# Rework of the residual-plus-output-bias buffer in the FFN phase: where the Vector engine computes it and how the last stage waits for it

A Trainium2 kernel in raw Bass, reviewed for correctness before it was run.

## The reference

~~~python
import numpy as np
import jax
import jax.numpy as jnp
def _softmax(x, axis=-1):
    return jax.nn.softmax(x, axis=axis)
def _gelu(x):
    return jax.nn.gelu(x, approximate=True)
def _silu(x):
    return jax.nn.silu(x)
def _sigmoid(x):
    return jax.nn.sigmoid(x)
def _layernorm(x, axis=-1, eps=1e-05):
    m = jnp.mean(x, axis=axis, keepdims=True)
    v = jnp.var(x, axis=axis, keepdims=True)
    return (x - m) / jnp.sqrt(v + eps)
def _scatter_add(tgt, idx, src, axis=0):
    return tgt.at[idx].add(src)
def _segment_sum(src, seg, n):
    return jax.ops.segment_sum(src, seg, n)
kernel_name = 'mk_metaformer_d1_conv_nhwc768_r4_41262d'
def setup_inputs(seed: int=0):
    np.random.seed(seed)
    _w = jnp.asarray
    def _rec_inputs():
        import jax
        import jax.numpy as jnp
        _gk = jax.random.key(seed)
        x = -0.0005963 + 1.001 * jax.random.normal(jax.random.fold_in(_gk, 1), (4, 32, 32, 192), jnp.float32)
        return x
    x = _rec_inputs()
    def _L0_conv_setup():
        import jax, jax.numpy as jnp
        import numpy as np
        B, H, W, C = (4, 32, 32, 192)
        NH = 12
        HD = C // NH
        def _get_rel_pos(q_size, k_size, rel_pos):
            q_coords = jnp.arange(q_size)[:, None] * max(k_size / q_size, 1.0)
            k_coords = jnp.arange(k_size)[None, :] * max(q_size / k_size, 1.0)
            rel = (q_coords - k_coords + (k_size - 1) * max(q_size / k_size, 1.0)).astype(jnp.int32)
            return rel_pos[rel]
        key = jax.random.key(seed)
        ks = jax.random.split(key, 12)
        s = 1.0 / np.sqrt(C)
        return {'hidden_states': jax.random.normal(ks[0], (B, H, W, C), jnp.float32), 'Wq': jax.random.normal(ks[1], (C, C), jnp.float32) * s, 'bq': jax.random.normal(ks[2], (C,), jnp.float32) * 0.02, 'Wk': jax.random.normal(ks[3], (C, C), jnp.float32) * s, 'bk': jax.random.normal(ks[4], (C,), jnp.float32) * 0.02, 'Wv': jax.random.normal(ks[5], (C, C), jnp.float32) * s, 'bv': jax.random.normal(ks[6], (C,), jnp.float32) * 0.02, 'Wp': jax.random.normal(ks[7], (C, C), jnp.float32) * s, 'bp': jax.random.normal(ks[8], (C,), jnp.float32) * 0.02, 'rel_h': jax.random.normal(ks[9], (2 * H - 1, HD), jnp.float32) * 0.02, 'rel_w': jax.random.normal(ks[10], (2 * W - 1, HD), jnp.float32) * 0.02}
    _L0_conv_all = _L0_conv_setup()
    _L0_conv_in = {k: v for k, v in _L0_conv_all.items() if k in ('Wq', 'bq', 'Wk', 'bk', 'Wv', 'bv', 'Wp', 'bp', 'rel_h', 'rel_w')}
    del _L0_conv_all
    def _L0_ffn_setup():
        import jax, jax.numpy as jnp
        import numpy as np
        QN, QP = (-8, 7)
        def round_pass(x):
            return x + jax.lax.stop_gradient(jnp.round(x) - x)
        def _quant_act(x, alpha_a):
            a = alpha_a.mean()
            return round_pass(jnp.clip(x / a, QN, QP))
        def _quant_w(w, alpha_w):
            return round_pass(jnp.clip(w / alpha_w[:, None], QN, QP))
        key = jax.random.key(seed)
        ks = jax.random.split(key, 9)
        B, S, D, H = (16, 256, 192, 768)
        def unif(k, shape):
            return jax.random.uniform(k, shape, jnp.float32, 0.02, 0.1)
        return {'x0': jax.random.normal(ks[0], (B, S, D), jnp.float32), 'w1': jax.random.normal(ks[1], (H, D), jnp.float32) * 0.02, 'b1': jax.random.normal(ks[2], (H,), jnp.float32) * 0.02, 'alpha_w1': unif(ks[3], (H,)), 'alpha_a1': unif(ks[4], (D,)), 'w2': jax.random.normal(ks[5], (D, H), jnp.float32) * 0.02, 'b2': jax.random.normal(ks[6], (D,), jnp.float32) * 0.02, 'alpha_w2': unif(ks[7], (D,)), 'alpha_a2': unif(ks[8], (H,))}
    _L0_ffn_all = _L0_ffn_setup()
    _L0_ffn_in = {k: v for k, v in _L0_ffn_all.items() if k in ('w1', 'b1', 'alpha_w1', 'alpha_a1', 'w2', 'b2', 'alpha_w2', 'alpha_a2')}
    del _L0_ffn_all
    return {'x': x, 'L0_conv_Wq': _L0_conv_in['Wq'], 'L0_conv_bq': _L0_conv_in['bq'], 'L0_conv_Wk': _L0_conv_in['Wk'], 'L0_conv_bk': _L0_conv_in['bk'], 'L0_conv_Wv': _L0_conv_in['Wv'], 'L0_conv_bv': _L0_conv_in['bv'], 'L0_conv_Wp': _L0_conv_in['Wp'], 'L0_conv_bp': _L0_conv_in['bp'], 'L0_conv_rel_h': _L0_conv_in['rel_h'], 'L0_conv_rel_w': _L0_conv_in['rel_w'], 'L0_ffn_w1': _L0_ffn_in['w1'], 'L0_ffn_b1': _L0_ffn_in['b1'], 'L0_ffn_alpha_w1': _L0_ffn_in['alpha_w1'], 'L0_ffn_alpha_a1': _L0_ffn_in['alpha_a1'], 'L0_ffn_w2': _L0_ffn_in['w2'], 'L0_ffn_b2': _L0_ffn_in['b2'], 'L0_ffn_alpha_w2': _L0_ffn_in['alpha_w2'], 'L0_ffn_alpha_a2': _L0_ffn_in['alpha_a2']}
def reference(x, L0_conv_Wq, L0_conv_bq, L0_conv_Wk, L0_conv_bk, L0_conv_Wv, L0_conv_bv, L0_conv_Wp, L0_conv_bp, L0_conv_rel_h, L0_conv_rel_w, L0_ffn_w1, L0_ffn_b1, L0_ffn_alpha_w1, L0_ffn_alpha_a1, L0_ffn_w2, L0_ffn_b2, L0_ffn_alpha_w2, L0_ffn_alpha_a2):
    import jax
    import jax.numpy as jnp
    def _L0_conv_ref(hidden_states, Wq, bq, Wk, bk, Wv, bv, Wp, bp, rel_h, rel_w):
        import jax, jax.numpy as jnp
        import numpy as np
        B, H, W, C = (4, 32, 32, 192)
        NH = 12
        HD = C // NH
        def _get_rel_pos(q_size, k_size, rel_pos):
            q_coords = jnp.arange(q_size)[:, None] * max(k_size / q_size, 1.0)
            k_coords = jnp.arange(k_size)[None, :] * max(q_size / k_size, 1.0)
            rel = (q_coords - k_coords + (k_size - 1) * max(q_size / k_size, 1.0)).astype(jnp.int32)
            return rel_pos[rel]
        b, h, w, c = hidden_states.shape
        hw = h * w
        x = hidden_states.reshape(b, hw, c)
        def heads(t):
            return t.reshape(b, hw, NH, HD).transpose(0, 2, 1, 3).reshape(b * NH, hw, HD)
        q = heads(x @ Wq + bq)
        k = heads(x @ Wk + bk)
        v = heads(x @ Wv + bv)
        attn = jnp.einsum('bqd,bkd->bqk', q, k) / np.sqrt(HD)
        Rh = _get_rel_pos(h, h, rel_h)
        Rw = _get_rel_pos(w, w, rel_w)
        rq = q.reshape(b * NH, h, w, HD)
        rel_bias_h = jnp.einsum('bhwc,hkc->bhwk', rq, Rh)
        rel_bias_w = jnp.einsum('bhwc,wkc->bhwk', rq, Rw)
        attn = (attn.reshape(b * NH, h, w, h, w) + rel_bias_h[:, :, :, :, None] + rel_bias_w[:, :, :, None, :]).reshape(b * NH, hw, hw)
        attn = jax.nn.softmax(attn, axis=-1)
        out = jnp.einsum('bqk,bkd->bqd', attn, v)
        out = out.reshape(b, NH, h, w, HD).transpose(0, 2, 3, 1, 4).reshape(b, h, w, c)
        return out @ Wp + bp
    def _L0_ffn_ref(x0, w1, b1, alpha_w1, alpha_a1, w2, b2, alpha_w2, alpha_a2):
        import jax, jax.numpy as jnp
        import numpy as np
        QN, QP = (-8, 7)
        def round_pass(x):
            return x + jax.lax.stop_gradient(jnp.round(x) - x)
        def _quant_act(x, alpha_a):
            a = alpha_a.mean()
            return round_pass(jnp.clip(x / a, QN, QP))
        def _quant_w(w, alpha_w):
            return round_pass(jnp.clip(w / alpha_w[:, None], QN, QP))
        xq = _quant_act(x0, alpha_a1)
        wq1 = _quant_w(w1, alpha_w1)
        x1 = jnp.einsum('bsd,hd->bsh', xq, wq1)
        x1 = x1 * alpha_w1 * alpha_a1.mean() + b1
        x1 = jax.nn.gelu(x1, approximate=False)
        x1 = jnp.clip(x1, -10.0, 10.0)
        hq = _quant_act(x1, alpha_a2)
        wq2 = _quant_w(w2, alpha_w2)
        x2 = jnp.einsum('bsh,dh->bsd', hq, wq2)
        x2 = x2 * alpha_w2 * alpha_a2.mean() + b2
        return x2
    def _gn(v, G=32, eps=1e-05):
        B_, H_, W_, C_ = v.shape
        g = v.reshape(B_, H_, W_, G, C_ // G)
        m = jnp.mean(g, axis=(1, 2, 4), keepdims=True)
        s = jnp.var(g, axis=(1, 2, 4), keepdims=True)
        return ((g - m) / jnp.sqrt(s + eps)).reshape(v.shape)
    def _ln_c(v, eps=1e-06):
        m = jnp.mean(v, axis=-1, keepdims=True)
        s = jnp.var(v, axis=-1, keepdims=True)
        return (v - m) / jnp.sqrt(s + eps)
    def _ln_t(v, eps=1e-05):
        m = jnp.mean(v, axis=-1, keepdims=True)
        s = jnp.var(v, axis=-1, keepdims=True)
        return (v - m) / jnp.sqrt(s + eps)
    def _to_tokens(v):
        B_, H_, W_, C_ = v.shape
        return v.reshape(B_, H_ * W_, C_)
    def _from_tokens(t, like):
        return t.reshape(like.shape)
    x = x + _L0_conv_ref(_ln_c(x), L0_conv_Wq, L0_conv_bq, L0_conv_Wk, L0_conv_bk, L0_conv_Wv, L0_conv_bv, L0_conv_Wp, L0_conv_bp, L0_conv_rel_h, L0_conv_rel_w)
    t = _to_tokens(x)
    t = t + _L0_ffn_ref(_ln_t(t), L0_ffn_w1, L0_ffn_b1, L0_ffn_alpha_w1, L0_ffn_alpha_a1, L0_ffn_w2, L0_ffn_b2, L0_ffn_alpha_w2, L0_ffn_alpha_a2)
    x = _from_tokens(t, x)
    return x
_drawn_inputs = setup_inputs
def setup_inputs(seed=0):
    import zlib
    import numpy as np
    out = dict(_drawn_inputs(seed))
    spreads = {}
    factors = {'L0_conv_bq': 23.13,
     'L0_conv_bk': 200.0,
     'L0_conv_rel_h': 8.0,
     'L0_conv_rel_w': 8.0,
     'L0_ffn_b1': 44.136,
     'L0_ffn_alpha_w1': 21.672,
     'L0_ffn_b2': 2.737,
     'L0_ffn_alpha_w2': 22.84,
     'L0_ffn_alpha_a2': 200.0,
     'L0_conv_bp': 2.695,
     'L0_ffn_w1': 8.0,
     'L0_ffn_w2': 8.0}
    for name, (base, spread) in spreads.items():
        noise = np.random.default_rng([zlib.crc32(name.encode()), seed]).standard_normal(out[name].shape)
        drawn = base * np.exp(spread * noise) if base else spread * noise
        out[name] = jnp.asarray(drawn.astype(out[name].dtype))
    for name, factor in factors.items():
        out[name] = (out[name] * factor).astype(out[name].dtype)
    return out
~~~

## The kernel before

This version gave wrong values:

~~~text
output 0 (4, 32, 32, 192): relative error 1.218e+00 (under 2e-2 is asked for); farthest at (2, 0, 6, 170): -3.7197508811950684 for 2.722809314727783
~~~

Parts that the change does not touch are left out, as marked.

~~~python
from contextlib import ExitStack
import concourse.bass as bass
from concourse import mybir
F32 = mybir.dt.float32
F16 = mybir.dt.float16
BF16 = mybir.dt.bfloat16
ALU = mybir.AluOpType
ACT = mybir.ActivationFunctionType
AX_X = mybir.AxisListType.X
P = 128
BATCH, GRID, C = 4, 32, 192
SEQ = GRID * GRID
TOKENS = BATCH * SEQ
NH = 12
HD = C // NH
QUAD = 4
NQUAD = NH // QUAD
QC = QUAD * HD
UNITS = BATCH * NQUAD
REL = 2 * GRID - 1
HALF = C // 2
GROUP = 512
TILES = GROUP // P
GROUPS = TOKENS // GROUP
HID = 768
HT = HID // P
KT = SEQ // P
SLOT = 32
PER = 8
CHUNKS = GRID // PER
BLK = GRID // 2
MAGIC = 1.5 * 2.0 ** 23
QN, QP = -8.0, 7.0
def need(eng, sem, value):
    if not isinstance(value, int) or value > 0:
        eng.wait_ge(sem, value)
class Group:
# ... lines 38 to 43 left out
FIRST, LAST = Group(0, 0), Group(GROUPS // 2 - 1, 1)
# ... lines 45 to 47 left out
class Phase:
# ... lines 49 to 55 left out
    def sb(self, name, shape, dt):
        return self.stack.enter_context(self.nc.sbuf_tensor(f"{self.name}_{name}", shape, dt))
    def ps(self, name, shape, dt):
        return self.stack.enter_context(self.nc.psum_tensor(f"{self.name}_{name}", shape, dt))
    def sem(self, name):
        return self.stack.enter_context(self.nc.semaphore(f"{self.name}_{name}"))
# ... lines 62 to 73 left out
class Operands(Keep):
    VARIANTS = 5
    TILE_ORDER = (2, 3, 4, 5, 6, 7, 0, 1)
    VARIANT_OF = (3, 4, 0, 0, 1, 1, 2, 2)
    SEGMENTS = ((3, 0, P), (4, P, P), (0, 2 * P, 2 * P), (1, 4 * P, 2 * P), (2, 6 * P, 2 * P))
    A_AT, MAX_ROW, B_AT = 4 * HD, 4 * HD + 2 * BLK, 4 * HD + 2 * BLK + 2
    N_LOADS = 4 + 4 + 1 + 2 * (4 + 5)
    N_HOT = 5
# ... lines 82 to 133 left out
    def load_hot(self, sp, hot_a, hot_b, ones):
# ... lines 135 to 138 left out
        for at, hot, n in rows:
            sp.dma_start(self.mix_k[0][at:at + n, :, :], hot[0:n, :].unsqueeze(1).to_broadcast([n, QUAD, SEQ])).then_inc(self.hot_out, 16)
    def copy_hot(self, sp):
        sp.wait_ge(self.hot_out, 16 * self.N_HOT)
# ... lines 143 to 147 left out
    def load_qkv(self, sp, image, i):
# ... lines 149 to 152 left out
        for r, part in enumerate((0, 0, 1, 1)):
            src = q_or_k(0, part).unsqueeze(1).to_broadcast([HD, self.VARIANTS, QUAD * SEQ])
            sp.dma_start(self.mix_q[i][r * HD:(r + 1) * HD, :, :, :].rearrange("p v j t -> p v (j t)"), src).then_inc(self.loaded[i], 16)
        for r, part in enumerate((0, 1, 0, 1)):
# ... lines 157 to 159 left out
    def load_bias(self, sp, u, i):
        ROW, COL = 0, 1
        a_parts = ((3, COL, 0), (0, ROW, 0), (1, COL, 0), (2, ROW, BLK))
        b_parts = ((3, ROW, 0), (4, ROW, BLK // 2), (0, COL, BLK), (1, ROW, BLK), (2, COL, BLK))
        for part in range(2):
            for at, n, fill in ((self.A_AT + part * BLK, BLK, a_parts), (self.B_AT + part * (BLK - 1), BLK - 1, b_parts)):
                for variant, t, first in fill:
                    src = self.bias_dram[bass.ds(u, 1), part, t, first * QUAD:(first + n) * QUAD, :]
                    src = src.rearrange("u (r j) q -> (u r) (j q)", j=QUAD)
                    if fill is a_parts and variant == 3:
                        sp.dma_start(self.mix_q[i][at:at + n, 3:5, :, :].rearrange("p v j t -> p v (j t)"),
                                     src.unsqueeze(1).to_broadcast([n, 2, QUAD * SEQ])).then_inc(self.loaded[i], 16)
                        continue
                    sp.dma_start(self.mix_q[i][at:at + n, variant, :, :].rearrange("p j t -> p (j t)"), src).then_inc(self.loaded[i], 16)
class FfnInputs(Keep):
    N_PARAMS = 3 + NH
    def __init__(self, nc, stack, area, x, wp, bp, b1, b2, att_dram):
# ... lines 177 to 183 left out
        rest = area[:, 2 * (x_len + att_len):]
        self.b2_row, self.b1_sb = rest[:, 0:C], rest[:, C:C + HT]
        self.params_in, self.wp_zeroed = self.sem("params_in"), self.sem("wp_zeroed")
        self.x_loaded = [self.sem(f"x_loaded{s}") for s in range(2)]
# ... lines 188 to 190 left out
    def load_biases(self, sp):
        for dst, src in ((self.b2_row, self.b2.partition_broadcast(P)), (self.b1_sb, self.b1)):
            sp.dma_start(dst[:, :], src).then_inc(self.params_in, 16)
    def load_wp(self, sp):
# ... lines 195 to 205 left out
class RelTables(Keep):
# ... lines 207 to 224 left out
    def load(self, sp):
        for t, src in enumerate((self.rel_h, self.rel_w)):
            for part in range(2):
                sp.dma_start(self.rel_rows[t][part * QC:(part + 1) * QC, :], src.unsqueeze(1).to_broadcast([HD, QUAD, REL])).then_inc(self.rel_in, 16)
    def make(self, dve):
        own, own2 = self.own, self.own2
        dve.wait_ge(self.mask_step, 2)
        dve.tensor_reduce(own[:, :], own2[:, :, :].rearrange("p a j -> p j a"), AX_X, ALU.add).then_inc(self.own_made, 1)
        dve.wait_ge(self.rel_in, 16 * 4)
        dve.wait_ge(self.own_made, 1)
# ... lines 235 to 240 left out
    def make_diff(self, pool, c):
# ... lines 242 to 245 left out
        for n in range(PER):
            a = first_row(c) + n
            last = pool.tensor_tensor(out=self.diff[c % CHUNKS][:, n, :].rearrange("p (r h) -> p r h", h=QUAD), in0=rel[:, a:a + GRID, :],
                                      in1=rel[:, a + GRID - 1:a + GRID, :].to_broadcast([P, GRID, QUAD]), op=ALU.subtract)
        last.then_inc(self.diff_done, 1)
    def make_high(self, act, c):
# ... lines 252 to 256 left out
def phase_project(nc, x, wq, bq, wk, bk, wv, bv, tables, ops, prepare, qk_dram, v_dram):
    with Phase(nc, "pr") as ph:
# ... lines 259 to 287 left out
        COL_TABLE_AT = ((1, 2), (GROUPS - 2, 1), (GROUPS - 1, 1), (GROUPS - 1, 2))
# ... lines 289 to 292 left out
        def _(sp):
# ... lines 294 to 308 left out
            def emit(g):
                if not (g.last or g.after(1).last):
                    sp.wait_ge(xn_done, g.n + 1)
                    load(g.after(2))
# ... lines 313 to 329 left out
        def _(pool):
# ... lines 331 to 334 left out
            def inverse_std(g):
                pool.wait_ge(aggr_done, g.n + 1)
                pool.tensor_tensor(out=var_eps[g.s][:, :], in0=meanvar[g.s][:, :, 1], in1=eps[:, :], op=ALU.add).then_inc(eps_done, 1)
                pool.wait_ge(eps_done, g.n + 1)
                pool.tensor_tensor(out=rstd[g.s][:, 0, :], in0=var_eps[g.s][:, :], in1=half_neg[:, :], op=ALU.pow).then_inc(pow_done, 1)
            inverse_std(FIRST)
            tables.make_mask(pool)
            def emit(g):
                if not g.last:
                    inverse_std(g.after(1))
                for c in range(3):
# ... lines 346 to 352 left out
        def _(dve):
            def normalise(g):
# ... lines 355 to 369 left out
                dve.wait_ge(newton, g.n * 3 + 2)
                dve.scalar_tensor_tensor(out=r1, in0=r2, scalar=1.5, in1=r0, op0=ALU.add, op1=ALU.mult).then_inc(newton, 1)
                dve.wait_ge(newton, g.n * 3 + 3)
                need(dve, t_done, g.n - 1)
# ... lines 374 to 388 left out
            def emit(g):
                if not g.last:
                    normalise(g.after(1))
                need(dve, lo_done, (g.n - 1) * 3)
                for c in range(3):
                    dve.wait_ge(qk_done, g.n * 3 + c + 1)
                    dve.tensor_scalar(full[g.s][:, c, :], qk_ps[c][:, :], b_qk[:, c:c + 1], s_qk[:, c:c + 1], ALU.add, ALU.mult).then_inc(f32_done, 1)
                dve.wait_ge(v_done, g.n + 1)
                need(dve, stored[g.s], g.it * (16 * per_group))
                for t in range(TILES):
                    last = dve.tensor_tensor(v_st[g.s][:, t, :, 0:HD], v_ps[:, t, 0:C].rearrange("p (h d) -> p h d", d=HD),
                                             b_v[:, :].rearrange("p (h d) -> p h d", d=HD), ALU.add)
                last.then_inc(v_out, 1)
                if g.first:
# ... lines 403 to 406 left out
        def _(act):
# ... lines 408 to 412 left out
            def emit(g):
                need(act, stored[g.s], g.it * (16 * per_group))
                for c in range(3):
                    act.wait_ge(f32_done, g.n * 3 + c + 1)
                    act.activation(parts[g.s][:, c, 0, :], full[g.s][:, c, :], ACT.Copy).then_inc(hi_done, 1)
                    if c == 0 and not g.last:
                        take_turned(g.after(1))
                if g.first:
# ... lines 421 to 424 left out
        def _(pe):
# ... lines 426 to 435 left out
            def emit(g):
                pe.wait_ge(xt_ready, g.n + 1)
                for c in range(3):
# ... lines 439 to 441 left out
                    last.then_inc(qk_done, 1)
                if not g.last:
                    turn(g.after(1))
                need(pe, v_out, g.n)
# ... lines 446 to 450 left out
def phase_rel_bias(nc, tables, bias_dram, ops, prepare):
    RING = 3
    TURN_AFTER = 4
    with Phase(nc, "rb") as ph:
# ... lines 455 to 491 left out
        def _(pe):
            for i, (quad, t) in enumerate(work):
                q = q_parts[quad][:, :, :].rearrange("p b (R C r c) -> p b R C r c", R=2, C=2, r=BLK)
                for ch in range(chunks):
# ... lines 496 to 499 left out
                    for j in range(PER):
                        at = ch * PER + j
                        rhs = q[:, :, at // BLK, :, at % BLK, :] if t == 0 else q[:, :, :, at // BLK, :, at % BLK]
                        for part in range(2):
                            last = pe.matmul(b_ps[k % RING][:, j, :, :], tables.tab[t][:, part, GRID - 1 - at, :], rhs, start=(part == 0), stop=(part == 1))
# ... lines 505 to 557 left out
def phase_attention(nc, ops, ffn_in, out_dram):
    STEPS = 2 * KT
    LAG = 2
    PRING = 4
    PIECES = QUAD * KT * 2
    PER_STEP = PIECES // STEPS
    LEAD = 3
    RING = 3
    with Phase(nc, "at") as ph:
        mix_q, mix_k, v_u, ident, ident16, sum_pick = ops.mix_q, ops.mix_k, ops.v_u, ops.ident, ops.ident16, ops.sum_pick
        MAX_ROW, TILE_ORDER = ops.MAX_ROW, ops.TILE_ORDER
# ... lines 569 to 596 left out
        BEFORE_FIRST = Unit(-1, -1, -1)
# ... lines 598 to 603 left out
        JOIN_AT, TURN_AT = {}, {}
# ... lines 605 to 608 left out
        O_AT = (LAG - 1, KT + LAG - 1)
        SUMS_AT = (O_AT[0] + 1, O_AT[1] + 1)
        SPREAD_AT = (SUMS_AT[0] + 1, SUMS_AT[1] + 1)
        BEFORE, AFTER = (0, 1, 1, 2, 2), 3
# ... lines 613 to 640 left out
        def wait_bank(pe, unit, *use):
            (kind, i), lag = before_of[use]
            if kind == "piece" and not (unit.last and lag == 0 and i >= PIECES):
                need(pe, reduced, (unit.u - lag) * PIECES + i + 1)
            if kind == "half":
                need(pe, norm_done, (unit.u - lag) * 2 + 1 - i)
            if kind == "maxima" and not (unit.last and lag == 0 and i < QUAD):
                need(pe, max_in, rows_in(unit.u - lag if i >= QUAD else unit.u - lag + 1, i))
            if unit.last and lag == 0 and (kind == "piece" and i >= PIECES or kind == "maxima" and i < QUAD):
                pe.wait_ge(reduced, UNITS * PIECES)
                pe.wait_ge(max_in, rows_in(unit.u, QUAD + 1 if use[0] == "maxima" else 2 * QUAD - 1))
        def rows_in(u, i):
            return u * 2 * QUAD + i + 1
        @block.gpsimd
        def _(pool):
            def spread_max(unit, half, pair):
                heads, cols = slice(2 * pair, 2 * pair + 2), slice(half * GROUP, (half + 1) * GROUP)
                rows = mix_q[unit.buf][MAX_ROW:MAX_ROW + 2, :, heads, cols]
                pool.wait_ge(max_in, rows_in(unit.u, half * QUAD + 2 * pair + 1))
                pool.tensor_copy(rows[:, 1:, :, :], rows[:, 0:1, :, :].to_broadcast([2, ops.VARIANTS - 1, 2, GROUP])).then_inc(max_spread, 1)
            ffn_in.clear(pool)
            pool.wait_ge(ffn_in.wp_zeroed, 1)
# ... lines 663 to 665 left out
            def emit(unit):
# ... lines 667 to 672 left out
                spread_max(unit, 1, 1)
                if not unit.last:
                    for pair in range(2):
                        spread_max(unit.after(1), 0, pair)
            each_unit(pool, emit)
        @block.sync
        def _(sp):
# ... lines 680 to 691 left out
            def emit(unit):
                if not unit.first:
                    store(unit.after(-1), 1)
                if not (isinstance(unit.u, int) and unit.u + 2 >= UNITS):
                    need(sp, pv_done, unit.u * STEPS)
                    load(unit.after(2))
# ... lines 698 to 708 left out
        def _(pe):
            def piece(unit, at):
                owner, i = (unit, at) if at < PIECES else (unit.after(1), at - PIECES)
                j, kh = i // (2 * TILES) % QUAD, i % 2
                qt = i // (PIECES // 2) * TILES + i // 2 % TILES
# ... lines 714 to 720 left out
            def turn(unit, half, pair):
                owner = unit if half == 1 else unit.after(1)
                pe.wait_ge(neg_done, (owner.u * 2 + half) * 2 + pair + 1)
                for j in (2 * pair, 2 * pair + 1):
# ... lines 725 to 752 left out
            def sums(unit, half):
                pe.wait_ge(o_out, unit.u * 2 + half + 1)
                need(pe, norm_done, unit.u * 2 + half)
                if not (unit.last and half == 1):
                    wait_bank(pe, unit.after(half), "half", half)
                for t in range(TILES):
                    last = pe.matmul(r_bank("half", half)[:, t * QUAD:(t + 1) * QUAD], o_sb[half][:, t * P:(t + 1) * P], sum_pick[:, :], start=True, stop=True)
                last.then_inc(sums_done, 1)
            def spread(unit, half):
                pe.wait_ge(inv_done, unit.u * 2 + half + 1)
                for t in range(TILES):
                    for j in range(QUAD):
                        at = t * QUAD + j
                        last = pe.matmul(r_bank("half", half)[j * SLOT:(j + 1) * SLOT, t * P:(t + 1) * P],
                                         inv[:, at:at + 1].to_broadcast([P, SLOT]), ident[:, :], start=True, stop=True, tile_position=(0, j * SLOT))
                last.then_inc(spread_done, 1)
            pe.wait_ge(consts, 4)
# ... lines 770 to 779 left out
            def emit(unit):
                nxt = unit.after(1)
                for n in range(STEPS):
                    if n % KT == 2:
                        pe.wait_ge(max_spread, unit.u * 4 + (n // KT + 1) * 2)
                    todo = [at for at in pieces(n) if at < PIECES or not unit.last]
                    if PIECES in todo and unit.first:
                        pe.wait_ge(ops.hot_copied, 32)
# ... lines 788 to 790 left out
                    for half, pair in turned_at(n):
                        if half == 1 or not unit.last:
                            turn(unit, half, pair)
                    for j in range(QUAD):
# ... lines 795 to 801 left out
                    if n >= LAG:
                        weigh(unit, n - LAG)
                    elif not unit.first:
                        weigh(unit.after(-1), STEPS + n - LAG)
                    for at in todo[AFTER:]:
                        piece(unit, at)
                    for half, owner in ((1, None if unit.first else unit.after(-1)), (0, unit)):
                        if owner and n == SUMS_AT[1 - half]:
                            sums(owner, half)
# ... lines 811 to 819 left out
        def _(act):
# ... lines 821 to 826 left out
            def row_max_in(unit, half, pair):
                owner = unit if half == 1 else unit.after(1)
                for j in (2 * pair, 2 * pair + 1):
                    act.wait_ge(max_rowed, rows_in(owner.u, half * QUAD + j))
# ... lines 831 to 836 left out
            def emit(unit):
                for n in range(STEPS):
                    for half, pair in turned_at(n):
                        if half == 1 or not unit.last:
                            row_max_in(unit, half, pair)
                    exps(unit, n)
                    if n == O_AT[0] and not unit.first:
                        take_out(unit.after(-1), 1)
                    if n == O_AT[1]:
# ... lines 846 to 851 left out
        def _(dve):
# ... lines 853 to 856 left out
            def join_max(unit, half, pair):
                owner = unit if half == 1 else unit.after(1)
                rows, count = slice(pair * 2 * TILES, (pair + 1) * 2 * TILES), (owner.u * 2 + half) * 2 + pair + 1
                dve.wait_ge(reduced, owner.u * PIECES + half * (PIECES // 2) + (pair + 1) * (PIECES // 4))
# ... lines 861 to 873 left out
            def step_pieces(unit, n):
                for half, pair in joined_at(n):
                    if half == 1 or not unit.last:
                        join_max(unit, half, pair)
                for at in pieces(n):
                    if at < PIECES or not unit.last:
                        reduce_piece(unit, at)
            for n in range(STEPS):
# ... lines 882 to 887 left out
            def emit(unit):
                for n in range(STEPS):
                    step_pieces(unit, n)
                    for half, owner in ((1, None if unit.first else unit.after(-1)), (0, unit)):
                        if owner and n == SUMS_AT[1 - half]:
                            invert(owner, half)
# ... lines 894 to 899 left out
class Weights(Keep):
# ... lines 901 to 943 left out
    def scales(self, dve):
# ... lines 945 to 947 left out
        link(dve.reciprocal(self.inv_w2[:, :], self.aw2_sb[:, :]))
        link(dve.tensor_reduce(step[:, 0:1], self.aa1_row[:, :], AX_X, ALU.add))
        link(dve.tensor_reduce(step[:, 1:2], self.aa2_row[:, :], AX_X, ALU.add))
        link(dve.tensor_scalar(step[:, 2:3], step[:, 0:1], 1.0 / C, None, ALU.mult))
        link(dve.tensor_scalar(step[:, 3:4], step[:, 1:2], 1.0 / HID, None, ALU.mult))
# ... lines 953 to 955 left out
        for at, edge, limit, op in ((0, 10.0, QP, ALU.min), (1, -10.0, QN, ALU.max)):
            link(dve.tensor_scalar(self.bound[:, at:at + 1], self.inv_a2, edge, MAGIC, ALU.mult, ALU.add))
            link(dve.tensor_scalar(self.bound[:, 2 + at:3 + at], self.bound[:, at:at + 1], MAGIC + limit, None, op))
    def quantise(self, dve, which):
        raw, out, inv = ((self.w1_f, self.w1_q, self.inv_w1), (self.w2_f, self.w2_q, self.inv_w2))[which]
        for i in range(raw.shape[1]):
            last = dve.tensor_scalar(raw[:, i, :], raw[:, i, :], inv[:, i:i + 1], MAGIC, ALU.mult, ALU.add)
        self.chain(dve, last)
        self.chain(dve, dve.tensor_scalar(raw, raw, MAGIC + QP, MAGIC + QN, ALU.min, ALU.max))
        dve.tensor_scalar(out, raw, -MAGIC, None, ALU.add).then_inc(self.quantised, 1)
    def turn(self, pe, which):
        pe.wait_ge(self.quantised, which + 1)
        if which == 0:
            pe.wait_ge(self.ident_made, 1)
            for h in range(2):
                for t in range(HT):
                    last = pe.transpose(self.w_ps[0:HALF, h, t * P:(t + 1) * P], self.w1_q[:, t, h * HALF:(h + 1) * HALF], self.ident[:, :])
        else:
            pe.wait_ge(self.copied, 1)
            for t in range(HT):
# ... lines 976 to 979 left out
    def finish(self, dve, which):
        dve.wait_ge(self.turned, which + 1)
        if which == 0:
            dve.tensor_copy(self.w1_t[:, :, :], self.w_ps[0:HALF, :, 0:HID]).then_inc(self.copied, 1)
        else:
            for i in range(2):
                dve.tensor_copy(self.w2_t[:, 3 * i:3 * i + 3, :],
                                self.w_ps[:, i, 0:HID].rearrange("p (t c) -> p t c", c=256)[:, :, 0:C])
def phase_ffn(nc, ffn_in, wt, out):
    with Phase(nc, "ff") as ph:
        wp_sb, b2_row, b1_sb, x_in, att = ffn_in.wp_sb, ffn_in.b2_row, ffn_in.b1_sb, ffn_in.x_in, ffn_in.att
        params_in, x_loaded, att_loaded, N_PARAMS = ffn_in.params_in, ffn_in.x_loaded, ffn_in.att_loaded, ffn_in.N_PARAMS
        ident = ph.sb("ident", [P, P], BF16)
        magic = ph.sb("magic", [P, 1], F32)
        half_neg = ph.sb("half_neg", [P, TILES], F32)
        eps = ph.sb("eps", [P, TILES], F32)
        y = [ph.sb(f"y{s}", [P, TILES, C], F32) for s in range(2)]
        y_b = [ph.sb(f"y_b{s}", [P, TILES, C], F32) for s in range(2)]
        stats = [ph.sb(f"stats{s}", [P, TILES, 6], F32) for s in range(2)]
        meanvar = [ph.sb(f"meanvar{s}", [P, TILES, 2], F32) for s in range(2)]
        var_eps = [ph.sb(f"var_eps{s}", [P, TILES], F32) for s in range(2)]
        rstd = [ph.sb(f"rstd{s}", [P, 3, TILES], F32) for s in range(2)]
        y_n = ph.sb("y_n", [P, TILES, C], F32)
        y_r = ph.sb("y_r", [P, TILES, C], F32)
        y_q = [ph.sb(f"y_q{s}", [P, TILES, C], BF16) for s in range(2)]
        y_t = [ph.sb(f"y_t{s}", [HALF, 2, GROUP], BF16) for s in range(2)]
        y_i = ph.sb("y_i", [P, TILES, C], BF16)
        lowest = ph.sb("lowest", [P, 1], F32)
        hid = ph.sb("hid", [P, HT, GROUP], F32)
        hid_i = ph.sb("hid_i", [P, HT, GROUP], BF16)
        hid_r = ph.sb("hid_r", [P, HT, GROUP], F32)
        hid_q = [ph.sb(f"hid_q{s}", [P, HT, GROUP], BF16) for s in range(2)]
        ffn = [ph.sb(f"ffn{s}", [P, TILES, C], F32) for s in range(2)]
        res = [ph.sb(f"res{s}", [P, TILES, C], F32) for s in range(2)]
        p_ps = ph.ps("p_ps", [P, TILES, 256], F32)
        t_ps = ph.ps("t_ps", [P, 2, GROUP], BF16)
        h_ps = [ph.ps(f"h_ps{i}", [P, GROUP], F32) for i in range(3)]
        f_ps = ph.ps("f_ps", [P, TILES, 256], F32)
        zeroed, ident_made, pool_consts, magic_made = (ph.sem(n) for n in ("zeroed", "ident_made", "pool_consts", "magic_made"))
        lowest_made = ph.sem("lowest_made")
        stored = [ph.sem(f"stored{s}") for s in range(2)]
        proj_done, y_done, yb_done, stats_done, aggr_done, eps_done, pow_done, newton = (
            ph.sem(n) for n in ("proj_done", "y_done", "yb_done", "stats_done", "aggr_done", "eps_done", "pow_done", "newton"))
        yn_done, yr_done, yi_done, yq_done, t_done, yt_ready = (
            ph.sem(n) for n in ("yn_done", "yr_done", "yi_done", "yq_done", "t_done", "yt_ready"))
        h_done, gelu_done, round_done, bound_done, hq_done = (
            ph.sem(n) for n in ("h_done", "gelu_done", "round_done", "bound_done", "hq_done"))
        f_done, scaled, res_done = (ph.sem(n) for n in ("f_done", "scaled", "res_done"))
        block = ph.block()
        out_v = out.rearrange("(n t p) c -> n p t c", t=TILES, p=P)
        half_h = HT // 2
        @block.sync
        def _(sp):
            def store(g):
                sp.wait_ge(res_done, g.n + 1)
                sp.dma_start(out_v[bass.ds(g.n, 1), :, :, :].rearrange("n p t c -> (n p) t c"), res[g.s][:, :, :]).then_inc(stored[g.s], 16)
            def emit(g):
                if not (g.last or g.after(1).last):
                    sp.wait_ge(y_done, g.n + 1)
                    ffn_in.load(sp, g.after(2))
                if not (g.first or g.after(-1).first):
                    store(g.after(-2))
            each_group(sp, emit)
            store(LAST.after(-1))
            store(LAST)
            for s in range(2):
                sp.wait_ge(stored[s], 16 * (GROUPS // 2))
        @block.gpsimd
        def _(pool):
            make_identity(pool, ident, zeroed, ident_made)
            pool.memset(eps[:, :], 1e-5).then_inc(pool_consts, 1)
            pool.memset(half_neg[:, :], -0.5).then_inc(pool_consts, 1)
            pool.wait_ge(pool_consts, 2)
            pool.wait_ge(params_in, 16 * N_PARAMS)
            def inverse_std(g):
                pool.wait_ge(aggr_done, g.n + 1)
                pool.tensor_tensor(out=var_eps[g.s][:, :], in0=meanvar[g.s][:, :, 1], in1=eps[:, :], op=ALU.add).then_inc(eps_done, 1)
                pool.wait_ge(eps_done, g.n + 1)
                pool.tensor_tensor(out=rstd[g.s][:, 0, :], in0=var_eps[g.s][:, :], in1=half_neg[:, :], op=ALU.pow).then_inc(pow_done, 1)
            inverse_std(FIRST)
            inverse_std(FIRST.after(1))
            def emit(g):
                if not (g.last or g.after(1).last):
                    inverse_std(g.after(2))
            each_group(pool, emit)
        @block.vector
        def _(dve):
            def residual(g):
                st, mv, rs = stats[g.s], meanvar[g.s], rstd[g.s]
                dve.wait_ge(x_loaded[g.s], (g.it + 1) * 16)
                dve.wait_ge(proj_done, g.n + 1)
                dve.tensor_tensor(y[g.s][:, :, :], p_ps[:, :, 0:C], x_in[g.s][:, :, :], ALU.add).then_inc(y_done, 1)
                dve.wait_ge(y_done, g.n + 1)
                dve.tensor_tensor(y_b[g.s][:, :, :], y[g.s][:, :, :], b2_row[:, :].unsqueeze(1).to_broadcast([P, TILES, C]), ALU.add)
                for t in range(TILES):
                    last = dve.bn_stats(st[:, t, :], y[g.s][:, t, :])
                last.then_inc(stats_done, 1)
                dve.wait_ge(stats_done, g.n + 1)
                dve.memset(rs[:, 1, :], 0.0)
                for t in range(TILES):
                    last = dve.bn_aggr(mv[:, t, :], st[:, t, :])
                last.then_inc(aggr_done, 1)
            def normalise(g):
                mv, rs = meanvar[g.s], rstd[g.s]
                dve.wait_ge(pow_done, g.n + 1)
                r0, r1, r2 = (rs[:, i, :] for i in range(3))
                dve.tensor_tensor(r1, r0, r0, ALU.mult).then_inc(newton, 1)
                dve.wait_ge(newton, g.n * 3 + 1)
                dve.scalar_tensor_tensor(out=r2, in0=r1, scalar=-0.5, in1=var_eps[g.s][:, :], op0=ALU.mult, op1=ALU.mult).then_inc(newton, 1)
                dve.wait_ge(newton, g.n * 3 + 2)
                dve.scalar_tensor_tensor(out=r1, in0=r2, scalar=1.5, in1=r0, op0=ALU.add, op1=ALU.mult).then_inc(newton, 1)
                dve.wait_ge(newton, g.n * 3 + 3)
                for t in range(TILES):
                    last = dve.tensor_scalar(y_n[:, t, :], y[g.s][:, t, :], mv[:, t, 0:1], rs[:, 1, t:t + 1], ALU.subtract, ALU.mult)
                last.then_inc(yn_done, 1)
                dve.wait_ge(yn_done, g.n + 1)
                dve.tensor_scalar(y_r[:, :, :], y_n[:, :, :], wt.inv_a1, MAGIC, ALU.mult, ALU.add).then_inc(yr_done, 1)
                dve.wait_ge(yr_done, g.n + 1)
                dve.tensor_scalar(y_i[:, :, :], y_r[:, :, :], MAGIC + QP, -MAGIC, ALU.min, ALU.add).then_inc(yi_done, 1)
                dve.wait_ge(yi_done, g.n + 1)
                need(dve, t_done, g.n - 1)
                dve.tensor_scalar(y_q[g.s][:, :, :], y_i[:, :, :], QN, None, ALU.max).then_inc(yq_done, 1)
            def stage_b(g, hf):
                part = slice(hf * half_h, (hf + 1) * half_h)
                dve.wait_ge(round_done, g.n * 2 + hf + 1)
                dve.tensor_scalar(hid_i[:, part, :], hid_r[:, part, :], wt.bound[:, 2:3], -MAGIC, ALU.min, ALU.add).then_inc(bound_done, 1)
                dve.wait_ge(bound_done, g.n * 2 + hf + 1)
                if hf == 0:
                    need(dve, f_done, g.n - 1)
                dve.tensor_scalar(hid_q[g.s][:, part, :], hid_i[:, part, :], lowest[:, 0:1], None, ALU.max).then_inc(hq_done, 1)
            def stage_c(g):
                dve.wait_ge(f_done, g.n + 1)
                for t in range(TILES):
                    last = dve.tensor_tensor(ffn[g.s][:, t, :], f_ps[:, t, 0:C], wt.s2_row[:, :], ALU.mult)
                last.then_inc(scaled, 1)
                dve.wait_ge(scaled, g.n + 1)
                need(dve, stored[g.s], g.it * 16)
                dve.tensor_tensor(res[g.s][:, :, :], ffn[g.s][:, :, :], y_b[g.s][:, :, :], ALU.add).then_inc(res_done, 1)
            dve.memset(magic[:, :], MAGIC).then_inc(magic_made, 1)
            dve.tensor_scalar(lowest[:, :], wt.bound[:, 3:4], -MAGIC, None, ALU.add).then_inc(lowest_made, 1)
            dve.wait_ge(lowest_made, 1)
            residual(FIRST)
            normalise(FIRST)
            residual(FIRST.after(1))
            def emit(g):
                if not g.last:
                    normalise(g.after(1))
                stage_b(g, 0)
                if not (g.last or g.after(1).last):
                    residual(g.after(2))
                stage_b(g, 1)
                if not g.first:
                    stage_c(g.after(-1))
            each_group(dve, emit)
            stage_c(LAST)
        @block.scalar
        def _(act):
            act.wait_ge(magic_made, 1)
            act.wait_ge(params_in, 16 * N_PARAMS)
            def emit(g):
                act.wait_ge(t_done, g.n + 1)
                need(act, h_done, (g.n - 1) * HT)
                act.activation(y_t[g.s][:, :, :], t_ps[0:HALF, :, :], ACT.Copy).then_inc(yt_ready, 1)
                need(act, round_done, g.n * 2)
                for t in range(HT):
                    act.wait_ge(h_done, g.n * HT + t + 1)
                    act.activation(hid[:, t, :], h_ps[t % 3][:, :], ACT.Gelu, bias=b1_sb[:, t:t + 1], scale=wt.s1[:, t:t + 1]).then_inc(gelu_done, 1)
                need(act, bound_done, g.n * 2)
                for hf in range(2):
                    part = slice(hf * half_h, (hf + 1) * half_h)
                    act.wait_ge(gelu_done, g.n * HT + (hf + 1) * half_h)
                    act.activation(hid_r[:, part, :], hid[:, part, :], ACT.Identity, bias=magic[:, 0:1], scale=wt.inv_a2).then_inc(round_done, 1)
            each_group(act, emit)
        @block.tensor
        def _(pe):
            def project(g):
                pe.wait_ge(att_loaded[g.s], (g.it + 1) * 16)
                need(pe, y_done, g.n)
                for t in range(TILES):
                    for quad in range(NQUAD):
                        last = pe.matmul(p_ps[:, t, 0:C], att[g.s][:, quad, t * P:(t + 1) * P], wp_sb[:, quad, :],
                                         start=(quad == 0), stop=(quad == NQUAD - 1))
                last.then_inc(proj_done, 1)
            def hidden(g):
                pe.wait_ge(yq_done, g.n + 1)
                need(pe, yt_ready, g.n)
                for t in range(TILES):
                    for h in range(2):
                        last = pe.transpose(t_ps[0:HALF, h, t * P:(t + 1) * P], y_q[g.s][:, t, h * HALF:(h + 1) * HALF], ident[:, :])
                last.then_inc(t_done, 1)
                pe.wait_ge(yt_ready, g.n + 1)
                for t in range(HT):
                    need(pe, gelu_done, g.n * HT + t - 2)
                    for h in range(2):
                        last = pe.matmul(h_ps[t % 3][:, :], wt.w1_t[:, h, t * P:(t + 1) * P], y_t[g.s][:, h, :], start=(h == 0), stop=(h == 1))
                    last.then_inc(h_done, 1)
            def second(g):
                need(pe, scaled, g.n)
                pe.wait_ge(hq_done, g.n * 2 + 2)
                for t in range(TILES):
                    for k in range(HT):
                        last = pe.matmul(f_ps[:, t, 0:C], hid_q[g.s][:, k, t * P:(t + 1) * P], wt.w2_t[:, k, :], start=(k == 0), stop=(k == HT - 1))
                last.then_inc(f_done, 1)
            pe.wait_ge(ident_made, 1)
            pe.wait_ge(params_in, 16 * N_PARAMS)
            project(FIRST)
            project(FIRST.after(1))
            def emit(g):
                hidden(g)
                if not (g.last or g.after(1).last):
                    project(g.after(2))
                if not g.first:
                    second(g.after(-1))
            each_group(pe, emit)
            second(LAST)
def build(nc, a, out):
    qk_dram = nc.dram_tensor("qk_parts", (BATCH, 3, 2, P, SEQ), F16).ap()
    v_dram = nc.dram_tensor("v_rows", (BATCH, P, KT, NH * SLOT), F32).ap()
    bias_dram = nc.dram_tensor("bias_parts", (UNITS, 2, 2, P, SEQ), F16).ap()
    att_dram = nc.dram_tensor("att", (GROUPS, P, NQUAD, GROUP), F32).ap()
    with ExitStack() as kept:
        weights = Weights(nc, kept, a["w1"], a["alpha_w1"], a["alpha_a1"], a["w2"], a["alpha_w2"], a["alpha_w2_cols"], a["alpha_a2"])
        mix_q0 = kept.enter_context(nc.sbuf_tensor("op_mix_q0", [P, Operands.VARIANTS, QUAD, SEQ], F16))
        ffn_in = FfnInputs(nc, kept, mix_q0, a["x"], a["Wp"], a["bp"], a["b1"], a["b2"], att_dram)
        with ExitStack() as attending:
            ops = Operands(nc, attending, mix_q0, qk_dram, v_dram, bias_dram)
            weights.place(ops)
            with ExitStack() as relating:
                tables = RelTables(nc, relating, ops, a["rel_h"], a["rel_w"])
                phase_project(nc, a["x"], a["Wq"], a["bq"], a["Wk"], a["bk"], a["Wv"], a["bv"], tables, ops, weights, qk_dram, v_dram)
                phase_rel_bias(nc, tables, bias_dram, ops, weights)
            phase_attention(nc, ops, ffn_in, att_dram)
        phase_ffn(nc, ffn_in, weights, out)
def kernel(**inputs):
    import numpy as _np
    import concourse.bacc as _bacc
    from concourse import mybir as _mybir
    from concourse.bass_utils import run_bass_kernel_spmd as _run
    nc = _bacc.Bacc("TRN2", target_bir_lowering=False, num_devices=1)
    arrays, args = {}, {}
    for name, value in inputs.items():
# ... lines 1221 to 1233 left out
        for key, array in laid.items():
            array = _np.ascontiguousarray(array)
            arrays[f"in_{key}"] = array
            args[key] = nc.dram_tensor(f"in_{key}", array.shape, _mybir.dt.from_np(array.dtype), kind="ExternalInput").ap()
    out = nc.dram_tensor("out_0", (TOKENS, C), _mybir.dt.float32, kind="ExternalOutput").ap()
# ... lines 1239 to 1242 left out
~~~

## The change

The bias-added residual `y_b` was computed inside `residual(g)`, ahead of its use, so its two buffers were overwritten before `stage_c` read them. The change moves the addition into its own step, `add_b2(g)`, issued after `stage_c(g - 2)` has used the buffer of the same parity. The first trip fills both buffers and later trips but the last fill one each. A semaphore, `yb_done`, orders each addition before the final sum that reads it.

~~~diff
--- before.py
+++ after.py
@@ -1069,9 +1069,8 @@
                 dve.wait_ge(x_loaded[g.s], (g.it + 1) * 16)
                 dve.wait_ge(proj_done, g.n + 1)
                 dve.tensor_tensor(y[g.s][:, :, :], p_ps[:, :, 0:C], x_in[g.s][:, :, :], ALU.add).then_inc(y_done, 1)
                 dve.wait_ge(y_done, g.n + 1)
-                dve.tensor_tensor(y_b[g.s][:, :, :], y[g.s][:, :, :], b2_row[:, :].unsqueeze(1).to_broadcast([P, TILES, C]), ALU.add)
                 for t in range(TILES):
                     last = dve.bn_stats(st[:, t, :], y[g.s][:, t, :])
                 last.then_inc(stats_done, 1)
                 dve.wait_ge(stats_done, g.n + 1)
@@ -1112,10 +1111,14 @@
                 for t in range(TILES):
                     last = dve.tensor_tensor(ffn[g.s][:, t, :], f_ps[:, t, 0:C], wt.s2_row[:, :], ALU.mult)
                 last.then_inc(scaled, 1)
                 dve.wait_ge(scaled, g.n + 1)
+                dve.wait_ge(yb_done, g.n + 1)
                 need(dve, stored[g.s], g.it * 16)
                 dve.tensor_tensor(res[g.s][:, :, :], ffn[g.s][:, :, :], y_b[g.s][:, :, :], ALU.add).then_inc(res_done, 1)
+            def add_b2(g):
+                dve.wait_ge(y_done, g.n + 1)
+                dve.tensor_tensor(y_b[g.s][:, :, :], y[g.s][:, :, :], b2_row[:, :].unsqueeze(1).to_broadcast([P, TILES, C]), ALU.add).then_inc(yb_done, 1)
             dve.memset(magic[:, :], MAGIC).then_inc(magic_made, 1)
             dve.tensor_scalar(lowest[:, :], wt.bound[:, 3:4], -MAGIC, None, ALU.add).then_inc(lowest_made, 1)
             dve.wait_ge(lowest_made, 1)
             residual(FIRST)
@@ -1129,8 +1132,12 @@
                     residual(g.after(2))
                 stage_b(g, 1)
                 if not g.first:
                     stage_c(g.after(-1))
+                else:
+                    add_b2(g)
+                if not g.last:
+                    add_b2(g.after(1))
             each_group(dve, emit)
             stage_c(LAST)
         @block.scalar
         def _(act):
~~~

## The check

The check is the build for the chip, then a run in the instruction-level simulator with its race detector on. The run must end, and the outputs must be finite and agree with the reference within bounds. The ways it can end:

A. it passes
B. a data race: two accesses to the same memory (SBUF, PSUM or DRAM) that nothing orders, a PSUM bank conflict among them
C. a semaphore race: a wait that different increments can meet, or an increment or clear that is not ordered with a wait and can change what the wait sees
D. deadlock or hang: instructions wait on each other for ever, whether the build finds the cycle, the simulator stops, or the run times out
E. NaN or inf turns up in an output or on the way
F. wrong values: finite, but they differ from the reference by more than the check allows
G. a read of memory that was never written or still holds another tile's data, or an access out of bounds
H. the build refuses the kernel: no space, an operand or instruction that the hardware rules do not allow, or a check of the builder such as low-precision accumulation
I. the chip stops the program with an error

## The review, before the run

**What the old fault was.** In the old `emit(g)`, `residual(g.after(2))` rewrote `y_b[g.s]`, while `stage_c(g)` runs only in `emit(g+1)`. Groups 0 to 5 therefore added the residual of group g+2, and only groups 6 and 7 were right. Six wrong groups of eight give a relative error near sqrt(0.75 · 2) = 1.22. This matches the reported 1.218, so no second fault is needed to explain that result.

**Lifetime of `y_b` after the change.** `emit(g)` runs `stage_c(g-1)` and then `add_b2(g+1)`, which writes the same parity. The last reader precedes the new writer in Vector program order. The value for group g+1 survives until `stage_c(g+1)` in `emit(g+2)`, because the next writer of that parity is `add_b2(g+3)`, issued after it. This is sound.

**Lifetime of `y`, the source of `add_b2` (least trusted place).** `y` also has two buffers, and `residual(g+2)` in `emit(g)` overwrites `y[g.s]`.
- Steady state: `add_b2(g+1)` in `emit(g)` reads `y[(g+1).s]`. `residual(g+1)` wrote it in `emit(g-1)`, and `residual(g+3)` replaces it only in `emit(g+1)`. This is correct for groups 1 to 7.
- First trip: the Vector order in `emit(0)` is `normalise(1)`, `stage_b(0, 0)`, `residual(2)`, `stage_b(0, 1)`, then the `else: add_b2(g)` branch with g = 0. `residual(2)` has already executed `tensor_tensor(y[0], p_ps, x_in[0])`. `add_b2(0)` therefore reads group 2's `y` and stores y(2) + b2 in `y_b[0]`.
- The wait `dve.wait_ge(y_done, g.n + 1)` asks for 1 when the count is already 3. It proves that y(0) was once written, not that it is still there.
- `stage_c(0)` then writes FFN(0) + y(2) + b2 for tokens 0 to 511.

One wrong group of eight gives an expected error of about sqrt(0.125 · 2) = 0.5, against the 2e-2 limit. All values stay finite. The accesses are ordered, because `residual(2)` itself waits for `y_done >= 3`, so this is not a race.

**Counts of `yb_done`.** `emit(0)` adds two and `emit(1)` to `emit(6)` add one each, for a total of 8. `stage_c(g-1)` in `emit(g)` needs g and finds g+1. `stage_c(LAST)` needs 8 and finds 8. No wait is unreachable. All increments come from the in-order Vector queue.

**Same-engine hazards.**
- Read after write on `y_b`: closed by `dve.wait_ge(yb_done, g.n + 1)`.
- Read after write on `y`: closed by the `y_done` wait.
- Write after read on `y_b`: `add_b2(g+1)` follows the `res` addition of `stage_c(g-1)` directly, with no wait on `res_done`. The Vector queue is strict FIFO and the earlier instruction streams its reads first. A detector that wants a semaphore even here would report a race, which is the main alternative.
- Write after read on `y`: `residual(g+3)` follows `add_b2(g+1)` after several waits on later Vector work in `normalise` and `stage_b`.

**Other points checked.**
- `b2_row`: the Vector engine waits `proj_done` first, and the Tensor engine waited for `params_in` before projecting.
- `x_in` reload: still gated by `y_done`, whose place did not move.
- `bn_stats` still reads `y` after its `y_done` wait. Removing the old addition does not affect statistics or `aggr_done`.
- `res` and `ffn`: unchanged, and `stored[g.s]` still guards `res`.
- Shapes, dtypes and the broadcast operand are unchanged. There are no new PSUM accesses and no new allocations; `yb_done` was already declared.
- `y_b[0]` and `y_b[1]` are both written in `emit(0)` before any read, so nothing is uninitialised.

Chances: A 3%, B 9%, C 1%, D 1%, E 0.5%, F 84%, G 0.5%, H 0.5%, I 0.5%.

Forecast: F.

## The result

The version failed with a data race.

~~~text
RaceCondition: Single-core race (core 0)
WRITE(ff_y_b0) without proper synchronization with prior op READ(ff_y_b0) which is DVE instruction #1349, but this WRITE is only synchronized with DVE instructions through #1348.
Prior Instruction I-11775 : DVE TensorTensor wait:S[ff_yb_done]>=1 out=[dt.float32@ff_res0_set:[[768, 128], [1, 768]]] in=[dt.float32@ff_ffn0_set:[[768, 128], [1, 768]], dt.float32@ff_y_b0_set:[[768, 128], [1, 768]]] op=AluOpType.add  update:S[ff_res_done]++1
Current Instruction I-11777 : DVE TensorTensor wait:S[ff_y_done]>=3 out=[dt.float32@ff_y_b0_set:[[768, 128], [1, 768]]] in=[dt.float32@ff_y0_set:[[768, 128], [1, 768]], dt.float32@op_mix_q0_set+4608:[[10240, 128], [0, 4], [1, 192]]] op=AluOpType.add  update:S[ff_yb_done]++1
~~~

## The repair

A later version passed the same check. Against the failing version:

~~~diff
--- before.py
+++ after.py
@@ -1111,36 +1111,36 @@
                 for t in range(TILES):
                     last = dve.tensor_tensor(ffn[g.s][:, t, :], f_ps[:, t, 0:C], wt.s2_row[:, :], ALU.mult)
                 last.then_inc(scaled, 1)
                 dve.wait_ge(scaled, g.n + 1)
                 dve.wait_ge(yb_done, g.n + 1)
                 need(dve, stored[g.s], g.it * 16)
                 dve.tensor_tensor(res[g.s][:, :, :], ffn[g.s][:, :, :], y_b[g.s][:, :, :], ALU.add).then_inc(res_done, 1)
             def add_b2(g):
                 dve.wait_ge(y_done, g.n + 1)
+                need(dve, res_done, g.n - 1)
                 dve.tensor_tensor(y_b[g.s][:, :, :], y[g.s][:, :, :], b2_row[:, :].unsqueeze(1).to_broadcast([P, TILES, C]), ALU.add).then_inc(yb_done, 1)
             dve.memset(magic[:, :], MAGIC).then_inc(magic_made, 1)
             dve.tensor_scalar(lowest[:, :], wt.bound[:, 3:4], -MAGIC, None, ALU.add).then_inc(lowest_made, 1)
             dve.wait_ge(lowest_made, 1)
             residual(FIRST)
             normalise(FIRST)
             residual(FIRST.after(1))
+            add_b2(FIRST)
             def emit(g):
                 if not g.last:
                     normalise(g.after(1))
                 stage_b(g, 0)
                 if not (g.last or g.after(1).last):
                     residual(g.after(2))
                 stage_b(g, 1)
                 if not g.first:
                     stage_c(g.after(-1))
-                else:
-                    add_b2(g)
                 if not g.last:
                     add_b2(g.after(1))
             each_group(dve, emit)
             stage_c(LAST)
         @block.scalar
         def _(act):
             act.wait_ge(magic_made, 1)
             act.wait_ge(params_in, 16 * N_PARAMS)
             def emit(g):
~~~

## Which parts matter

Each of these was run through the same check:

- only the part of the repair at lines 1120 to 1120 (from `dve.tensor_tensor(y_b[g.s][:, :, :], y[g.s][:, :, :], b2_row[:, :].uns`) of the failing version: gave wrong values ("output 0 (4, 32, 32, 192): relative error 4.966e-01 (under 2e-2 is asked for); farthest at (0, 6, 7, 84): -3.0996646881103516 for 3.1106390953063965")
- only the part of the repair at lines 1127 to 1127 (from `def emit(g):`) of the failing version: failed with a data race, as before
- only the part of the repair at lines 1136 to 1137 (from `else:`) of the failing version: read memory that it had not written, or went out of bounds ("RuntimeError: Attempt to read data for sbuf tensor ff_y_b0 (id: 77) accessed memory that's potentially conflicting with /   - op_mix_q1 (line 57, ")
- the repair without its part at lines 1120 to 1120 (from `dve.tensor_tensor(y_b[g.s][:, :, :], y[g.s][:, :, :], b2_row[:, :].uns`) of the failing version: failed with a data race, as before
- the repair without its part at lines 1127 to 1127 (from `def emit(g):`) of the failing version: read memory that it had not written, or went out of bounds ("RuntimeError: Attempt to read data for sbuf tensor ff_y_b0 (id: 77) accessed memory that's potentially conflicting with /   - op_mix_q1 (line 57, ")
- the repair without its part at lines 1136 to 1137 (from `else:`) of the failing version: gave wrong values ("output 0 (4, 32, 32, 192): relative error 4.966e-01 (under 2e-2 is asked for); farthest at (0, 6, 7, 84): -3.0996646881103516 for 3.1106390953063965")

## Why

**The race.** In `emit(1)` the Vector engine issues `stage_c(0)` and then `add_b2(2)`. Both touch `y_b[0]`: the final sum of `stage_c(0)` reads it, and the addition of `add_b2(2)` overwrites it. The tool names this pair. The reader waits `ff_yb_done>=1`, which is `g.n + 1` for group 0, and the writer waits `ff_y_done>=3`, which is group 2.

Nothing between the two proves that the read has ended. The writer's only wait is `dve.wait_ge(y_done, g.n + 1)`. It was met by `residual(2)` in `emit(0)`, and `residual(3)` in `emit(1)` had since waited for a count of 4. The reader increments `res_done`, but the Vector engine never waits on that before the write.

The tool says that the write is ordered only "through #1348", while the read is #1349. This agrees with the code. `stage_c(0)` waits on `scaled`, which covers the last `ffn` multiply, the Vector operation just before the sum. For group 0, `need(dve, stored[g.s], g.it * 16)` adds no wait. That #1348 is that multiply is inferred from this order.

`emit(1)` is the first trip where a buffer is reused this closely. In `emit(0)`, `y_b[0]` and `y_b[1]` are written before anything has read them. The version before put the write inside `residual`, away from the last reader, with waits on later Vector work in `normalise` between them. It ran to the end and gave wrong values.

**The second fault.** `add_b2(g)` in the `else` branch runs in `emit(0)` after `residual(2)` has replaced `y[0]`. Group 0 therefore gets group 2's residual. The race stopped the check before any comparison of outputs.

**The repair.**
- `need(dve, res_done, g.n - 1)` removes the race. The previous reader of the same buffer is `stage_c(g-2)`, which brings `res_done` to g − 1. For group 2 the wait is 1; for groups 0 and 1 there is none. This is real ordering against the read's completion, not only a way to quiet the check. Alone it removes the race and leaves relative error 4.966e-01; the repair without it races as before.
- `add_b2(FIRST)` before the loop and the removal of the `else` branch have nothing to do with the race. Together they cure the wrong values.
- Removing the `else` branch alone leaves `y_b[0]` unwritten. `add_b2(1)` raises `yb_done` to 1, so the wait of `stage_c(0)` passes and it reads bytes that nothing wrote as `y_b[0]`; the run reports them as potentially conflicting with `op_mix_q1`. The repair without `add_b2(FIRST)` ends the same way.
- Keeping the `else` branch beside `add_b2(FIRST)` overwrites the good value, and 4.966e-01 returns.

The farthest element of both runs that gave 4.966e-01, (0, 6, 7, 84), is inside group 0.

**Not settled.** No run shows whether the unordered write would have changed any value.

## On a chip

Nothing shown settles whether the race itself does harm: the PSUM page of the Trainium skill calls the Vector queue strict FIFO, and here both operations walk `y_b0` in the same order, so each read probably precedes its overwrite, but the hazard that the VectorE page measures between operations without a semaphore is a stale read after a write, not this write after a read. The second fault would do harm on a chip, because program order alone puts group 2's residual into group 0.

## The review in hindsight

The review found the pair that raced but let it pass. Under the lifetime of `y_b` it wrote "The last reader precedes the new writer in Vector program order" and closed the point with "This is sound." It later noted that `add_b2(g+1)` follows the `res` addition "directly, with no wait on `res_done`", called a report there "the main alternative", and gave it 9%. The assumption left unchecked was that program order on one engine counts as ordering for the race detector.

Its own text held the contrast: for `y` it relied on "several waits on later Vector work", and for `y_b` it had none to quote. Counting `y_done` at `add_b2(2)` would have shown that the only wait was already met before the read was issued.

Its chosen letter rested on a real fault. The run with only the `res_done` wait added gave 4.966e-01 with its farthest element in group 0, against a predicted error of about 0.5. The mistake was in discounting the race, which the check reported first.

## What to carry to other kernels

When a write to a reused buffer is moved to just behind its last reader on the same engine, look for a wait that covers that reader's completion; the race detector here did not accept program order. Check whether the waits in front of the write were already met before the reader was issued, because such waits cannot cover that reader's completion. When a step is moved later in a loop, check its sources on the first trip as well as its destination: a counting semaphore shows that a value was once written, not that it is still there.
